# A change to a kernel

A Trainium2 kernel in Tile for eight cores. Each change is traced through the code before it is run; then its result is given, and at the end why.

## The inputs

From the reference program:

~~~python
kernel_name = 'mk_recurrent_d1_jaxref_r2_e43003'
_drawn_inputs = setup_float32
def setup_float32(seed: int=0):
    np.random.seed(seed)
    _w = jnp.asarray
    def _L0_attn_setup():
        import jax, jax.numpy as jnp
        import numpy as np
        B, C, L = (64, 256, 2048)
        key = jax.random.key(0)
        x = jax.random.normal(key, (B, C, L), dtype=jnp.float32)
        return {'x': x}
    _L0_attn_in = _L0_attn_setup()
    def _L0_ffn_setup():
        import jax, jax.numpy as jnp
        import numpy as np
        def sparsemax(z):
            E = z.shape[-1]
            z_sorted = -jnp.sort(-z, axis=-1)
            z_cum = jnp.cumsum(z_sorted, axis=-1)
            k = jnp.arange(1, E + 1, dtype=z.dtype)
            support = 1.0 + k * z_sorted > z_cum
            k_z = jnp.sum(support, axis=-1, keepdims=True)
            tau_sum = jnp.take_along_axis(z_cum, k_z.astype(jnp.int32) - 1, axis=-1)
            tau = (tau_sum - 1.0) / k_z.astype(z.dtype)
            return jnp.maximum(z - tau, 0.0)
        key = jax.random.key(0)
        ks = jax.random.split(key, 6)
        B, S, D_IN, D_OUT, E, R = (8, 1024, 2048, 2048, 8, 16)
        x = jax.random.normal(ks[0], (B, S, D_IN), dtype=jnp.float32)
        W_base = jax.random.normal(ks[1], (D_OUT, D_IN), dtype=jnp.float32) * D_IN ** (-0.5)
        b_base = jax.random.normal(ks[2], (D_OUT,), dtype=jnp.float32) * 0.01
        W_router = jax.random.normal(ks[3], (E, D_IN), dtype=jnp.float32) * D_IN ** (-0.5)
        b_router = jnp.zeros((E,), dtype=jnp.float32)
        lora_A = jax.random.normal(ks[4], (E, D_IN, R), dtype=jnp.float32) * D_IN ** (-0.5)
        lora_B = jnp.zeros((E, R, D_OUT), dtype=jnp.float32)
        return {'x': x, 'W_base': W_base, 'b_base': b_base, 'W_router': W_router, 'b_router': b_router, 'lora_A': lora_A, 'lora_B': lora_B}
    _L0_ffn_in = _L0_ffn_setup()
    _d = {'L0_attn_x': _L0_attn_in['x'], 'L0_ffn_W_base': _L0_ffn_in['W_base'], 'L0_ffn_b_base': _L0_ffn_in['b_base'], 'L0_ffn_W_router': _L0_ffn_in['W_router'], 'L0_ffn_b_router': _L0_ffn_in['b_router'], 'L0_ffn_lora_A': _L0_ffn_in['lora_A'], 'L0_ffn_lora_B': _L0_ffn_in['lora_B']}
    _x0 = _d['L0_attn_x']
    _d['L0_attn_x'] = jax.random.normal(jax.random.fold_in(jax.random.key(0), 1), (2, 2048, 2048), dtype=_x0.dtype)
    del _x0
    return _d
def setup_float32(seed=0):
    import zlib
    import numpy as np
    out = dict(_drawn_inputs(seed))
    spreads = {'L0_ffn_b_router': (0.0, 0.658), 'L0_ffn_lora_B': (0.0, 0.1)}
    factors = {'L0_ffn_b_base': 8.0}
    for name, (base, spread) in spreads.items():
        noise = np.random.default_rng([zlib.crc32(name.encode()), seed]).standard_normal(out[name].shape)
        drawn = base * np.exp(spread * noise) if base else spread * noise
        out[name] = jnp.asarray(drawn.astype(out[name].dtype))
    for name, factor in factors.items():
        out[name] = (out[name] * factor).astype(out[name].dtype)
    return out
def setup_inputs():
    return {k: jnp.asarray(v).astype(jnp.bfloat16) for k, v in setup_float32(0).items()}
~~~

## The kernel

This version passes the check below.

~~~python
from concourse import mybir, bass
from concourse.libnrt import PhysicalAddress, get_dma_mask_from_physical, logical_to_physical_core_id
BF = mybir.dt.bfloat16
F32 = mybir.dt.float32
I32 = mybir.dt.int32
ACT = mybir.ActivationFunctionType
ALU = mybir.AluOpType
AX = mybir.AxisListType
ET = mybir.EngineType
P = 128
D = 2048
KT = 16
NQ = 4
QW = 512
JW = 64
NT = 4
E = 8
R = 16
EPS = 1e-5
def input_shard_spec():
    return {"L0_attn_x": (None, ("core_a", "core_b", "hbm"), None)}
def kernel(tc, ins, outs):
    nc = tc.nc
    x_d = ins["L0_attn_x"]
    W_d = ins["L0_ffn_W_base"]
    b_d = ins["L0_ffn_b_base"]
    Wr_d = ins["L0_ffn_W_router"]
    br_d = ins["L0_ffn_b_router"]
    A_d = ins["L0_ffn_lora_A"]
    B_d = ins["L0_ffn_lora_B"]
    out = outs[0]
    out_v = out.rearrange("n (r ct p) (q c) -> n ct q p r c", r=8, ct=2, q=NQ)
    groups = [list(range(8))]
    class Pinned:
        def __init__(self, engine):
            self._engine = engine
        def __getattr__(self, name):
            call = getattr(self._engine, name)
            def issue(*args, **kwargs):
                return tc.keep_in_program_order(call(*args, **kwargs))
            return issue
    V, S, T, G, L = Pinned(nc.vector), Pinned(nc.scalar), Pinned(nc.tensor), Pinned(nc.gpsimd), Pinned(nc.sync)
    def last_on(engine):
        return next(i for i in reversed(nc.cur_bb.bb.instructions) if i.engine == engine)
    def gate(ins, dep):
        tc.add_manual_dep(
            ins.ins, dep.ins.name,
            mybir.DependencyInfo(mybir.DependencyClass.Sync, mybir.DependencyReason.DATA), reason="load order",
        )
    with (
        tc.sbuf_pool(name="const", bufs=1) as cp,
        tc.sbuf_pool(name="big", bufs=1) as big,
        tc.sbuf_pool(name="work", bufs=4) as wk,
        tc.sbuf_pool(name="small", bufs=1) as sm,
        tc.psum_pool(name="pt", bufs=2) as pt_pool,
        tc.psum_pool(name="ph", bufs=1) as ph_pool,
        tc.psum_pool(name="pg", bufs=1) as pg_pool,
        tc.psum_pool(name="pm", bufs=4) as pm_pool,
        tc.tile_pool(name="dram", bufs=1, space=bass.MemoryType.DRAM) as dp,
    ):
        idb = cp.tile([P, P], BF, name="idb")
        G.memset(idb[:], 1.0)
        G.affine_select(
            out=idb[:], in_=idb[:], pattern=[[-1, P]], base=0, channel_multiplier=1,
            compare_op=ALU.is_equal, fill=0.0,
        )
        idf = cp.tile([P, P], F32, name="idf")
        G.memset(idf[:], 1.0)
        G.affine_select(
            out=idf[:], in_=idf[:], pattern=[[-1, P]], base=0, channel_multiplier=1,
            compare_op=ALU.is_equal, fill=0.0,
        )
        nhalf = sm.tile([P, 1], F32, name="nhalf")
        G.memset(nhalf[:], -0.5)
        ones1 = sm.tile([P, 1], BF, name="ones1")
        V.memset(ones1[:], 1.0)
        smask = sm.tile([P, NT, E], F32, name="smask")
        V.memset(smask[:], 1.0)
        V.memset(smask[:, :, 0:1], 0.0)
        invk = sm.tile([P, NT, E], F32, name="invk")
        for e in range(E):
            V.memset(invk[:, :, e:e + 1], 1.0 / (e + 1))
        ones_r = sm.tile([1, P], BF, name="ones_r")
        V.memset(ones_r[:], 1.0)
        warm = sm.tile([P, 1], F32, name="warm")
        V.memset(warm[:], 0.0)
        epsq = sm.tile([P, 1], F32, name="epsq")
        V.memset(epsq[:], 0.25 * EPS)
        wz = sm.tile([P, QW], BF, name="wz")
        V.memset(wz[:], 0.0)
        pwarm = pg_pool.tile([P, QW], F32, name="pg")
        def spin(count):
            for _ in range(count):
                T.matmul(pwarm[:], wz[:, 0:P], wz[:], start=True, stop=True)
        sts = [sm.tile([P, 4, 6], F32, name=f"st{t}") for t in range(NT)]
        for t in (1, 2, 3):
            V.memset(sts[t][:, 3, 0:1], 512.0)
        ORDER = [0, 2, 1, 3]
        stage = big.tile([P, 2, D], BF, name="stage")
        land = big.tile([P, 3 * D], BF, name="land")
        w_nat = [stage[0:JW, 0, :], stage[0:JW, 1, :], land[0:JW, 2 * D:], land[JW:P, 2 * D:]]
        x_sb = [big.tile([P, D], BF, name=f"x{t}") for t in range(NT)]
        def load_x(q, t):
            n, ct = divmod(t, 2)
            return q.dma_start(out=x_sb[t][:], in_=x_d[n, ct * P:(ct + 1) * P, :])
        def load_w(eng, pid, q):
            return eng.dma_start(out=w_nat[q], in_=W_d[bass.ds(pid * JW + q * QW, JW), :])
        for h in range(2):
            L.dma_start(out=x_sb[0][:, h * 1024:(h + 1) * 1024], in_=x_d[0, 0:P, h * 1024:(h + 1) * 1024])
        apid = nc.scalar.partition_id()
        load_w(S, apid, 0)
        load_w(S, apid, 1)
        load_x(S, 2)
        S.activation(warm[:], warm[:], ACT.Abs_reciprocal_sqrt, bias=epsq[:], scale=0.25)
        pid = nc.sync.partition_id()
        a_nat = land[:, 0:D].rearrange("p (e k r) -> p e k r", e=E, k=KT)
        r_nat = sm.tile([P, E, KT], BF, name="r_nat")
        br_bc = sm.tile([P, E], BF, name="br_bc")
        wsend = [big.tile([P, KT, JW], BF, name=f"wsend{q}") for q in range(NQ)]
        wT = [big.tile([P, 8, KT, JW], BF, name=f"wT{q}") for q in range(NQ)]
        g_sb = sm.tile([P, 2 * KT], F32, name="g_sb")
        gall = sm.tile([P, 8, 2 * KT], F32, name="gall")
        NSB = 2
        rdr = [dp.tile([7, P, QW], BF, name=f"rdr{i}") for i in range(3)]
        rsb = [big.tile([P, 7, QW], BF, name=f"rsb{i}") for i in range(NSB)]
        xn = [big.tile([P, D], BF, name=f"xn{t}") for t in range(NT)]
        xT = big.tile([P, KT, NT * P], BF, name="xT")
        mvs = [sm.tile([P, 2], F32, name=f"mv{t}") for t in range(NT)]
        rst = [sm.tile([P, 1], F32, name=f"rst{t}") for t in range(NT)]
        sums = [sm.tile([P, 2], F32, name=f"sums{t}") for t in range(NT)]
        negm = [sm.tile([P, 1], F32, name=f"negm{t}") for t in range(NT)]
        def transposes(src):
            ps = [pt_pool.tile([P, 8, P], BF, name="pt") for half in range(2)]
            for half in range(2):
                for kk in range(8):
                    T.transpose(ps[half][:, kk, :], src[:, half * 8 + kk, :], idb[:])
            return ps
        def w_transpose(q, k0, k1, pool, name):
            ps = pool.tile([P, k1 - k0, JW], BF, name=name)
            src = w_nat[q].rearrange("p (d k) -> p k d", k=KT)
            for k in range(k0, k1):
                T.transpose(ps[:, k - k0, :], src[:, k, :], idb[0:JW, 0:JW])
            return ps
        def w_transpose23(half):
            src = land[:, 2 * D:].rearrange("p (d k) -> p k d", k=KT)
            ps = pt_pool.tile([P, 8, P], BF, name="pt")
            for kk in range(8):
                T.transpose(ps[:, kk, :], src[:, half * 8 + kk, :], idb[:])
            return ps
        def w_evac23(ps):
            for half in range(2):
                for q in (2, 3):
                    S.mul(wsend[q][:, half * 8:(half + 1) * 8, :], ps[half][:, :, (q - 2) * JW:(q - 1) * JW], 0.5)
        def w_evac(q, ps, base, cuts):
            for k0, k1 in zip(cuts, cuts[1:]):
                ev = S.mul(wsend[q][:, k0:k1, :], ps[:, k0 - base:k1 - base, :], 0.5)
            return ev
        def x_transpose(t):
            return transposes(xn[t][:].rearrange("p (d k) -> p k d", k=KT))
        def x_evac(t, ps, half, eng, k0=0, k1=8):
            dst = xT[:, half * 8 + k0:half * 8 + k1, t * P:(t + 1) * P]
            if eng is V:
                V.tensor_copy(out=dst, in_=ps[half][:, k0:k1, :])
            else:
                S.copy(out=dst, in_=ps[half][:, k0:k1, :])
        def bn(t, c):
            V.bn_stats(out=sts[t][:, c, :], in_=x_sb[t][:, c * 512:(c + 1) * 512])
        def bn_end(t, triples=8):
            V.bn_aggr(out=mvs[t][:], in_=sts[t][:].rearrange("p a b -> p (a b)")[:, 0:triples * 3])
            V.tensor_scalar(out=rst[t][:], in0=mvs[t][:, 1:2], scalar1=0.25, scalar2=0.25 * EPS, op0=ALU.mult, op1=ALU.add)
        def act_sum(t):
            S.activation(xn[t][:], x_sb[t][:], ACT.Copy, accum_out=sums[t][:, 0:1])
            S.mul(negm[t][:], sums[t][:, 0:1], -1.0 / D)
        def act_sq(t):
            S.activation(xn[t][:], x_sb[t][:], ACT.Square, bias=negm[t][:], accum_out=sums[t][:, 1:2])
        def act_end(t):
            V.tensor_scalar(out=mvs[t][:, 0:1], in0=negm[t][:], scalar1=-1.0, scalar2=None, op0=ALU.mult)
            V.tensor_scalar(out=rst[t][:], in0=sums[t][:, 1:2], scalar1=0.25 / D, scalar2=0.25 * EPS, op0=ALU.mult, op1=ALU.add)
        def rpow(t):
            G.tensor_tensor(out=rst[t][:], in0=rst[t][:], in1=nhalf[:], op=ALU.pow)
        def act_bn(t, c):
            cs = slice(c * 512, (c + 1) * 512)
            S.activation(xn[t][:, cs], x_sb[t][:, cs], ACT.Copy, scale=-1.0 / 512, accum_out=negm[t][:])
            S.activation(xn[t][:, cs], x_sb[t][:, cs], ACT.Square, bias=negm[t][:], accum_out=sts[t][:, c, 2:3])
            S.mul(sts[t][:, c, 1:2], negm[t][:], -1.0)
        def bn_end_act(t, triples=8):
            V.bn_aggr(out=mvs[t][:], in_=sts[t][:].rearrange("p a b -> p (a b)")[:, 0:triples * 3])
            S.activation(rst[t][:], mvs[t][:, 1:2], ACT.Abs_reciprocal_sqrt, bias=epsq[:], scale=0.25)
        def norm(t):
            for k in (slice(0, 8), slice(8, KT)):
                V.tensor_scalar(
                    out=xn[t][:].rearrange("p (d k) -> p d k", k=KT)[:, :, k], in0=x_sb[t][:].rearrange("p (d k) -> p d k", k=KT)[:, :, k],
                    scalar1=mvs[t][:, 0:1], scalar2=rst[t][:], op0=ALU.subtract, op1=ALU.mult,
                )
        h_sb = sm.tile([P, NT, E * R], F32, name="h_sb")
        z = sm.tile([P, NT, E], F32, name="z")
        zs = sm.tile([P, NT, E], F32, name="zs")
        zc = sm.tile([P, NT, E], F32, name="zc")
        tau = sm.tile([P, NT], F32, name="tau")
        wgt = sm.tile([P, NT, E], F32, name="wgt")
        hw = sm.tile([P, NT, E * R], BF, name="hw")
        hwT = cp.tile([P, NT, P], BF, name="hwT")
        acomb = cp.tile([P, KT, E * R + E], BF, name="acomb")
        def make_acomb():
            V.tensor_scalar(
                out=acomb[:, :, 0:E * R].rearrange("p k (e r) -> p k e r", e=E),
                in0=a_nat.rearrange("p e k r -> p k e r"), scalar1=0.5, scalar2=None, op0=ALU.mult,
            )
            V.tensor_scalar(
                out=acomb[:, :, E * R:], in0=r_nat[:].rearrange("p e k -> p k e"), scalar1=0.5, scalar2=None, op0=ALU.mult,
            )
        def lora_a(j):
            t = ORDER[j]
            ps = pg_pool.tile([P, E * R + E], F32, name="pg") if j == 1 else ph_pool.tile([P, E * R + E], F32, name="ph")
            for k in range(KT):
                T.matmul(ps[:], xT[:, k, t * P:(t + 1) * P], acomb[:, k, :], start=(k == 0), stop=(k == KT - 1))
            return ps
        def lora_evac(j, ps):
            V.tensor_copy(out=h_sb[:, j, :], in_=ps[:, 0:E * R])
            V.tensor_tensor(out=z[:, j, :], in0=ps[:, E * R:], in1=br_bc[:], op=ALU.add)
        def sparsemax(j0, j1):
            m = j1 - j0
            for j in range(j0, j1):
                V.max(out=zs[:, j, :], in_=z[:, j, :])
            sl = slice(j0, j1)
            V.tensor_tensor_scan(
                out=zc[:, sl].rearrange("p t e -> p (t e)"), data0=smask[:, sl].rearrange("p t e -> p (t e)"),
                data1=zs[:, sl].rearrange("p t e -> p (t e)"), initial=0.0, op0=ALU.mult, op1=ALU.add,
            )
            V.scalar_tensor_tensor(out=zc[:, sl], in0=zc[:, sl], scalar=-1.0, in1=invk[:, sl], op0=ALU.add, op1=ALU.mult)
            V.tensor_reduce(out=tau[:, sl], in_=zc[:, sl], axis=AX.X, op=ALU.max)
            V.tensor_tensor(out=wgt[:, sl], in0=z[:, sl], in1=tau[:, sl].unsqueeze(2).broadcast_to([P, m, E]), op=ALU.subtract)
            V.tensor_scalar(out=wgt[:, sl], in0=wgt[:, sl], scalar1=0.0, scalar2=None, op0=ALU.max)
            V.tensor_tensor(
                out=hw[:, sl].rearrange("p t (e r) -> p (t e) r", e=E),
                in0=h_sb[:, sl].rearrange("p t (e r) -> p (t e) r", e=E),
                in1=wgt[:, sl].rearrange("p t e -> p (t e)").unsqueeze(2).broadcast_to([P, m * E, R]),
                op=ALU.mult,
            )
        def hw_transpose(j0, j1):
            psh = pt_pool.tile([P, NT, P], BF, name="pt")
            for j in range(j0, j1):
                T.transpose(psh[:, j, :], hw[:, j, :], idb[:])
            V.tensor_copy(out=hwT[:, j0:j1], in_=psh[:, j0:j1, :])
        Dt = [big.tile([P, D], BF, name=f"D{ct}") for ct in range(2)]
        prods = {}
        def diff(ct):
            V.tensor_tensor(out=Dt[ct][:], in0=xn[2 + ct][:], in1=xn[ct][:], op=ALU.subtract)
        def prod(n, ct):
            prods[n, ct] = stage[:, n, :] if ct == 0 else land[:, n * D:(n + 1) * D]
            V.tensor_tensor(out=prods[n, ct], in0=xn[n * 2 + ct][:], in1=Dt[ct][:], op=ALU.mult)
        def main_w(ps, q, t, k0, k1, r0=0, r1=8, first=True):
            for k in range(k0, k1):
                T.matmul(
                    ps[:, r0 * JW:r1 * JW].rearrange("p (r j) -> p r j", r=r1 - r0), xT[:, k, t * P:(t + 1) * P],
                    wT[q][:, r0:r1, k, :], start=first and k == 0, stop=False,
                )
        def main_b(ps, q, t, r0=0, r1=8):
            T.matmul(
                ps[:, r0 * JW:r1 * JW], hwT[:, ORDER.index(t), :], B_sb[:, q * QW + r0 * JW:q * QW + r1 * JW],
                start=False, stop=True,
            )
        def pm():
            return pm_pool.tile([P, QW], F32, name="pm")
        def silu(ps, q, c0=0, c1=QW):
            f = wk.tile([P, QW], F32, name="f", bufs=3)
            V.tensor_tensor(out=f[:, c0:c1], in0=ps[:, c0:c1], in1=b_bc[:, q * QW + c0:q * QW + c1], op=ALU.add)
            g = wk.tile([P, QW], BF, name="g", bufs=5)
            S.activation(g[:, c0:c1], f[:, c0:c1], ACT.Silu)
            return g
        tsrc = [sm.tile([KT, 2], F32, name=f"tsrc{q}") for q in range(NQ)]
        tok = [sm.tile([KT, 8, 2], F32, name=f"tok{q}") for q in range(NQ)]
        qv = sm.tile([KT, 2, P], BF, name="qv")
        def q_bcast(q):
            qb = wk.tile([P, 2, QW], BF, name="qb", bufs=1)
            for n in range(2):
                ps = pt_pool.tile([P, QW], F32, name="pt")
                for kk in range(4):
                    T.matmul(ps[:, kk * P:(kk + 1) * P], idb[0:KT, q * 4 + kk:q * 4 + kk + 1].broadcast_to([KT, P]), qv[:, n, :], start=True, stop=True)
                S.copy(out=qb[:, n, :], in_=ps[:])
            return qb
        def make_s(q, t, qb):
            n, ct = divmod(t, 2)
            cs = slice(q * QW, (q + 1) * QW)
            pr = wk.tile([P, QW], BF, name="pr", bufs=2)
            V.tensor_tensor(out=pr[:], in0=qb[:, n, :], in1=Dt[ct][:, cs], op=ALU.mult)
            V.tensor_tensor(out=xn[t][:, cs], in0=xn[t][:, cs], in1=pr[:], op=ALU.add)
        def flat(q):
            return wT[q][:].rearrange("p r k j -> p (r k j)")
        def landing(i):
            q, j = divmod(i, NT)
            if q == 0:
                if j < 2:
                    return rsb[j], rsb[j][:]
                return rdr[j - 2], rdr[j - 2][:].rearrange("r p c -> p r c")
            half = j % 2
            if j < 2:
                return wT[q - 1], flat(q - 1)[:, half * 4096:half * 4096 + 7 * QW].rearrange("p (r c) -> p r c", r=7)
            if q == 3:
                return wT[0], flat(0)[:, half * 4096:half * 4096 + 7 * QW].rearrange("p (r c) -> p r c", r=7)
            if q == 2:
                return rsb[half], rsb[half][:]
            if half == 0:
                return land, land[:, 0:7 * QW].rearrange("p (r c) -> p r c", r=7)
            return rdr[2], rdr[2][:].rearrange("r p c -> p r c")
        sent = []
        def finish(cc, slots, q, t, g, c0=0, c1=QW, dest=None, local=None):
            n, ct = divmod(t, 2)
            part = c1 - c0 < QW
            o = wk.tile([P, QW // 2], BF, name="oh", bufs=6) if part else wk.tile([P, QW], BF, name="o", bufs=3)
            oc, cs = slice(c0, c1), slice(q * QW + c0, q * QW + c1)
            V.tensor_tensor(out=o[:], in0=g[:, oc], in1=xn[t][:, cs], op=ALU.mult)
            done = V.tensor_tensor(out=o[:], in0=o[:], in1=x_sb[t][:, cs], op=ALU.add)
            view = landing(q * NT + ORDER.index(t))[1][:, :, oc] if dest is None else dest
            cuts = {1: [1, 8], 2: [1, 7, 8], 3: [1, 3, 7, 8]}[len(slots)]
            parts = list(zip(cuts, cuts[1:], [cc.sems[i] for i in slots]))
            for arm in tc.SwitchCoreId([ET.Pool, ET.SP], n=128):
                r = arm.logical % 8
                root = PhysicalAddress.from_phys(logical_to_physical_core_id(arm.logical - r, arm.node_id_4))
                if r:
                    mask = get_dma_mask_from_physical(arm.pa.phys, root.phys)
                    low, c = 0, 0
                    for bit in range(16):
                        if mask >> bit & 1 and c < 8:
                            low |= 1 << bit
                            c += 1
                    cc.remote_dma(view[:, r - 1, :], o[:], remote_sem=next(s for lo, hi, s in parts if lo <= r < hi), pid=root.pnc, routing_id=root.rid, dma_engine_mask=low, local_sem=local)
                    if local is not None:
                        if o not in sent:
                            sent.append(o)
                        if len(slots) == 2:
                            cc.wait_inc(local, len(sent) * 8, acquire_for_writing=[b[:] for b in sent])
                else:
                    nc.sync.dma_start(out=out_v[n, ct, q, :, 0, oc], in_=o[:])
                    for lo, hi, arrived in parts:
                        cc.wait_inc(arrived, (hi - lo) * 8, acquire=[view[:, lo - 1:hi - 1, :]])
                        nc.sync.dma_start(out=out_v[n, ct, q, :, lo:hi, oc], in_=view[:, lo - 1:hi - 1, :])
            return done
        with tc.collective(
            replica_groups=groups,
            shared_outs=[b[:] for b in wT + rdr + rsb + tok + [gall, land]],
            sems=15,
        ) as cc:
            W0, W1, W23, G_SEM, CREDIT, TILE, LOCAL = (0, 2, 3, 4), 1, 14, 5, 6, 10, 13
            SLOT = [
                ((0,), (2,), (3,), (4,)), ((G_SEM,), (TILE,), (TILE + 1,), (TILE + 2,)),
                ((0,), (2,), (W1,), (CREDIT,)), ((G_SEM,),),
            ]
            SLOT_HALF = [(TILE,), (TILE + 1,), (3,), (4,), (CREDIT + 1, CREDIT + 2), (0, 2, TILE + 2)]
            def credit(q, release):
                for b in release:
                    V.memset(b, 0.0)
                V.memset(tsrc[q][:], 0.0)
                sem = cc.sems[CREDIT + q]
                with tc.issue_after(last_on(ET.Pool)):
                    inc = cc.remote_dma_broadcast_einops(tok[q][:], tsrc[q][:], remote_sem=sem, repeat="R p f -> S p R f")
                return sem, inc, tok[q]
            def take(c):
                cc.wait_inc(c[0], c[1], acquire=[c[2][:]], block_collective=True)
            owed = {}
            def gather(dst, src, sem, buf, wait=True):
                with tc.issue_after(last_on(ET.Pool)):
                    inc = cc.remote_dma_broadcast_einops(dst, src, remote_sem=sem, repeat="R p f -> S p R f")
                owed[sem] = owed.get(sem, 0) + inc
                if wait:
                    cc.wait_inc(sem, owed[sem], acquire=[buf])
            def gather_w(q, k0=0, k1=KT, sem=None, wait=False):
                dst = wT[q][:, :, k0:k1, :]
                gather(
                    dst.rearrange("p r k j -> p r (k j)"), wsend[q][:, k0:k1, :].rearrange("p k j -> p (k j)"),
                    cc.sems[sem], dst, wait,
                )
            spin(7)
            wa = w_transpose(0, 0, 4, pt_pool, "pt")
            wb = w_transpose(0, 4, KT, pt_pool, "pt")
            w_evac(0, wa, 0, (0, 4))
            for c in range(4):
                bn(0, c)
            bn_end_act(0)
            w_ev = w_evac(0, wb, 4, (4, 8, KT))
            for i in range(4):
                gather_w(0, i * 4, i * 4 + 4, W0[i], wait=True)
            b_bc = cp.tile([P, D], BF, name="b_bc")
            B_sb = cp.tile([P, D], BF, name="B_sb")
            gate(load_x(L, 1), w_ev)
            L.dma_start(out=a_nat, in_=A_d.rearrange("e (p k) r -> p e k r", p=P))
            L.dma_start(out=r_nat[:], in_=Wr_d.rearrange("e (p k) -> p e k", p=P))
            L.dma_start(out=br_bc[:], in_=br_d[:].unsqueeze(0).broadcast_to([P, E]))
            load_x(L, 3)
            L.dma_start(
                out=land[:, 2 * D:], in_=W_d.rearrange("(q c) d -> q c d", q=NQ)[2:4, bass.ds(pid * JW, JW), :],
            )
            L.dma_start(out=B_sb[:], in_=B_d.rearrange("e r o -> (e r) o"))
            L.dma_start(out=b_bc[:], in_=b_d[:].unsqueeze(0).broadcast_to([P, D]))
            w1 = w_transpose(1, 0, KT, ph_pool, "ph")
            spin(1)
            act_bn(2, 3)
            norm(0)
            x0 = x_transpose(0)
            spin(1)
            bn(2, 0)
            x_evac(0, x0, 0, V, 0, 4)
            x_evac(0, x0, 0, S, 4, 8)
            bn(2, 1)
            bn(2, 2)
            bn_end_act(2, 7)
            x_evac(0, x0, 1, S)
            norm(2)
            w_evac(1, w1, 0, (0, 8, KT))
            p00 = pm()
            main_w(p00, 0, 0, 0, 8)
            x2 = x_transpose(2)
            x_evac(2, x2, 0, V)
            x_evac(2, x2, 1, S)
            diff(0)
            prod(0, 0)
            main_w(p00, 0, 0, 8, KT)
            gather_w(1, 0, KT, W1, wait=True)
            act_bn(1, 3)
            for c in range(3):
                bn(1, c)
            bn_end_act(1, 7)
            S.activation(warm[:], warm[:], ACT.Silu)
            norm(1)
            make_acomb()
            p02 = pm()
            main_w(p02, 0, 2, 0, KT)
            act_bn(3, 3)
            bn(3, 0)
            x1 = x_transpose(1)
            x_evac(1, x1, 0, V)
            x_evac(1, x1, 1, S)
            l0 = lora_a(0)
            bn(3, 1)
            lora_evac(0, l0)
            bn(3, 2)
            bn_end(3, 7)
            rpow(3)
            prod(1, 0)
            wt0 = w_transpose23(0)
            lora_evac(1, lora_a(1))
            wt1 = w_transpose23(1)
            w_evac23([wt0, wt1])
            gather_w(2, 0, 12, W23)
            norm(3)
            diff(1)
            lora_evac(2, lora_a(2))
            p01 = pm()
            main_w(p01, 0, 1, 0, 4)
            x3 = x_transpose(3)
            x_evac(3, x3, 0, S)
            x_evac(3, x3, 1, S)
            prod(0, 1)
            V.tensor_tensor(out=prods[0, 0], in0=prods[0, 0], in1=prods[0, 1], op=ALU.add)
            prod(1, 1)
            V.tensor_tensor(out=prods[1, 0], in0=prods[1, 0], in1=prods[1, 1], op=ALU.add)
            sparsemax(0, 3)
            psg = pg_pool.tile([P, 2, KT], F32, name="pg")
            def gram(n):
                for k in range(KT):
                    T.matmul(psg[:, n, k:k + 1], prods[n, 0][:, k * P:(k + 1) * P], ones1[:], start=True, stop=True)
            main_w(p01, 0, 1, 4, KT)
            gram(0)
            l3 = lora_a(3)
            p03 = pm()
            main_w(p03, 0, 3, 0, 2)
            gram(1)
            S.copy(out=g_sb[:], in_=psg[:].rearrange("p n k -> p (n k)"))
            gather(gall[:], g_sb[:], cc.sems[G_SEM], gall[:])
            gather_w(2, 12, KT, W23)
            gather_w(3, 0, KT, W23)
            cc.wait_inc(cc.sems[W23], owed[cc.sems[W23]], acquire=[wT[2][:], wT[3][:]])
            lora_evac(3, l3)
            main_w(p03, 0, 3, 2, 7)
            hw_transpose(0, 3)
            main_w(p03, 0, 3, 7, 9)
            gs = sm.tile([P, 2 * KT], F32, name="gs")
            V.tensor_reduce(out=gs[:], in_=gall[:].rearrange("p r f -> p f r"), axis=AX.X, op=ALU.add)
            main_b(p00, 0, 0)
            main_b(p02, 0, 2)
            psgt = pg_pool.tile([KT, 2, P], F32, name="pg")
            for n in range(2):
                T.transpose(psgt[:, n, :], gs[:, n * KT:(n + 1) * KT], idf[:])
            gt = sm.tile([KT, 2 * P], F32, name="gt")
            S.activation(gt[:], psgt[:].rearrange("k n f -> k (n f)"), ACT.Tanh, scale=0.125 / (D ** 0.5))
            sparsemax(3, 4)
            for n in range(2):
                V.tensor_scalar(
                    out=qv[:, n, :], in0=gt[:, n * P:(n + 1) * P], scalar1=0.25, scalar2=0.25 if n == 0 else -0.25,
                    op0=ALU.mult, op1=ALU.add,
                )
            q_dr = dp.tile([2, D], BF, name="q_dr")
            L.dma_start(out=q_dr[:].rearrange("n (k f) -> k n f", k=KT), in_=qv[:])
            L.dma_start(out=stage[:, 0:2, QW:], in_=q_dr[:, QW:].unsqueeze(0).broadcast_to([P, 2, D - QW]))
            main_b(p01, 0, 1)
            main_w(p03, 0, 3, 9, 12)
            hw_transpose(3, 4)
            qb = q_bcast(0)
            g00 = silu(p00, 0)
            main_w(p03, 0, 3, 12, KT)
            main_b(p03, 0, 3)
            g02 = silu(p02, 0)
            def put(j, t, g):
                make_s(0, t, qb)
                finish(cc, SLOT[0][j], 0, t, g)
            put(0, 0, g00)
            g01 = silu(p01, 0)
            put(1, 2, g02)
            g03 = silu(p03, 0)
            c = credit(0, [])
            put(2, 1, g01)
            put(3, 3, g03)
            for q in range(1, NQ):
                qb = stage[:, 0:2, q * QW:(q + 1) * QW]
                take(c)
                for j, t in enumerate(ORDER):
                    ps = pm()
                    if (q, j) == (NQ - 1, NT - 2):
                        take(c)
                    if q == NQ - 1 and j >= NT - 3:
                        for half in range(2):
                            i = (j - NT + 3) * 2 + half
                            c0, c1 = half * QW // 2, (half + 1) * QW // 2
                            if half:
                                ps = pm()
                            if i == 5:
                                T.matmul(ps[:, c0:c1], ones_r[:], b_bc[0:1, q * QW + c0:q * QW + c1], start=True, stop=False)
                            main_w(ps, q, t, 0, KT, half * 4, half * 4 + 4, first=i < 5)
                            main_b(ps, q, t, half * 4, half * 4 + 4)
                            if half == 0:
                                make_s(q, t, qb)
                            if i == 5:
                                g = wk.tile([P, QW], BF, name="g", bufs=5)
                                S.activation(g[:, c0:c1], ps[:, c0:c1], ACT.Silu)
                            else:
                                g = silu(ps, q, c0, c1)
                            flat_at = (flat(2)[:, 4096:], flat(2)[:, 6144:], flat(0), flat(0)[:, 4096:], land, flat(1))[i]
                            finish(
                                cc, SLOT_HALF[i], q, t, g, c0, c1,
                                flat_at[:, 0:7 * QW // 2].rearrange("p (r c) -> p r c", r=7), cc.sems[LOCAL] if i < 5 else None,
                            )
                        continue
                    main_w(ps, q, t, 0, KT)
                    main_b(ps, q, t)
                    make_s(q, t, qb)
                    g = silu(ps, q)
                    if j == NT - 1:
                        c = credit(q, {0: [], 1: [r[0:1, 0, 0:2] for r in rsb], 2: [wT[0][0:1, 0, 0, 0:2], wT[0][0:1, 4, 0, 0:2], land[0:1, 0:2]]}[q])
                    finish(cc, SLOT[q][j], q, t, g)
                    if (q, j) == (NQ - 1, 0):
                        c = credit(q, [wT[0][0:1, 0, 0, 0:2], wT[0][0:1, 4, 0, 0:2], land[0:1, 0:2], wT[1][0:1, 0, 0, 0:2], wT[1][0:1, 4, 0, 0:2]])
~~~

## The check

Each version is built for the chip and then run in the instruction-level simulator with its race detector on. The run must end, and the outputs must be finite and agree with the reference within bounds. A version can fail by a data race, a semaphore race, a deadlock, NaN or inf, wrong values, a read of memory that it has not written, or a refusal by the build. The simulator fills memory that was never written with NaN and refuses most reads of bytes that still belong to an earlier tile. Tile gives a tile its slot at its first write; tiles of one tag take their slots in the order in which the code first writes them, while other ready work may be reordered; a deadlock over slots is found when the kernel is built.

## Change 1, to the kernel above

~~~diff
--- before.py
+++ after.py
@@ -290,9 +290,9 @@
         def landing(i):
             q, j = divmod(i, NT)
             if q == 0:
-                if j < 2:
-                    return rsb[j], rsb[j][:]
-                return rdr[j - 2], rdr[j - 2][:].rearrange("r p c -> p r c")
+                if j >= 2:
+                    return rsb[j - 2], rsb[j - 2][:]
+                return rdr[j], rdr[j][:].rearrange("r p c -> p r c")
             half = j % 2
             if j < 2:
                 return wT[q - 1], flat(q - 1)[:, half * 4096:half * 4096 + 7 * QW].rearrange("p (r c) -> p r c", r=7)
@@ -339,22 +339,23 @@
         with tc.collective(
             replica_groups=groups,
             shared_outs=[b[:] for b in wT + rdr + rsb + tok + [gall, land]],
-            sems=15,
+            sems=13,
         ) as cc:
-            W0, W1, W23, G_SEM, CREDIT, TILE, LOCAL = (0, 2, 3, 4), 1, 14, 5, 6, 10, 13
+            W0, W1, W23, G_SEM, CREDIT, TILE, LOCAL = (0, 2, 3, 4), 1, 12, 5, (6, 7, 1, 12), 8, 11
             SLOT = [
                 ((0,), (2,), (3,), (4,)), ((G_SEM,), (TILE,), (TILE + 1,), (TILE + 2,)),
-                ((0,), (2,), (W1,), (CREDIT,)), ((G_SEM,),),
+                ((0,), (2,), (3,), (4,)), ((CREDIT[0],),),
             ]
-            SLOT_HALF = [(TILE,), (TILE + 1,), (3,), (4,), (CREDIT + 1, CREDIT + 2), (0, 2, TILE + 2)]
+            SLOT_HALF = [(G_SEM,), (TILE,), (TILE + 1,), (TILE + 2,), (0, 2), (CREDIT[1], W1, 3)]
             def credit(q, release):
                 for b in release:
                     V.memset(b, 0.0)
                 V.memset(tsrc[q][:], 0.0)
-                sem = cc.sems[CREDIT + q]
+                sem = cc.sems[CREDIT[q]]
                 with tc.issue_after(last_on(ET.Pool)):
                     inc = cc.remote_dma_broadcast_einops(tok[q][:], tsrc[q][:], remote_sem=sem, repeat="R p f -> S p R f")
-                return sem, inc, tok[q]
+                owed[sem] = owed.get(sem, 0) + inc
+                return sem, owed[sem], tok[q]
             def take(c):
                 cc.wait_inc(c[0], c[1], acquire=[c[2][:]], block_collective=True)
             owed = {}
@@ -548,4 +549,4 @@
                         c = credit(q, {0: [], 1: [r[0:1, 0, 0:2] for r in rsb], 2: [wT[0][0:1, 0, 0, 0:2], wT[0][0:1, 4, 0, 0:2], land[0:1, 0:2]]}[q])
                     finish(cc, SLOT[q][j], q, t, g)
                     if (q, j) == (NQ - 1, 0):
-                        c = credit(q, [wT[0][0:1, 0, 0, 0:2], wT[0][0:1, 4, 0, 0:2], land[0:1, 0:2], wT[1][0:1, 0, 0, 0:2], wT[1][0:1, 4, 0, 0:2]])
+                        c = credit(q, [wT[0][0:1, 0, 0, 0:2], wT[0][0:1, 4, 0, 0:2], land[0:1, 0:2], wT[1][0:1, 0, 0, 0:2], wT[1][0:1, 4, 0, 0:2], rsb[0][0:1, 0, 0:2]])
~~~

### Trace

1. Hunks, in order.
 - `landing`: for q=0, positions 0 and 1 now land in `rdr[0]`, `rdr[1]` (DRAM), and positions 2 and 3 in `rsb[0]`, `rsb[1]` (SBUF).
 - `sems=13`, with the constants renumbered: `W23` 14→12, `CREDIT` becomes the tuple (6, 7, 1, 12), `TILE` 10→8, `LOCAL` 13→11.
 - `SLOT`: the q=2 row is 0, 2, 3, 4; q=3 position 0 uses semaphore 6.
 - `SLOT_HALF`: 5; 8; 9; 10; (0, 2); (7, 1, 3).
 - `credit`: indexes `CREDIT[q]`, adds its `inc` to `owed[sem]` and returns `owed[sem]` in place of `inc`.
 - Last `credit` (q=3): one more release, `rsb[0][0:1, 0, 0:2]`.

2. Index range. The largest indices used are `W23` = 12 and `CREDIT[3]` = 12, with `LOCAL` = 11 and `TILE + 2` = 10. `sems=13` gives 0..12, so nothing is out of range.

3. Landing shapes. `rdr` tiles are `[7, P, QW]`, rearranged `"r p c -> p r c"`; `rsb` tiles are `[P, 7, QW]`. Both give a `[128, 7, 512]` view, and both lists are in `shared_outs`. There are three `rdr` tiles, so index 0 or 1 is legal, and `rsb` has `NSB = 2`. `rdr[2]` stays with q=1 position 3. Closed.

4. Does the new q=0 landing collide with q=2 positions 2 and 3, which use `rsb[0]` and `rsb[1]`? `credit(1, ...)` runs `V.memset(b, 0.0)` on a corner of both `rsb` tiles. On the root, that write must follow the sync-queue DMAs that read those tiles out, and those follow the waits on semaphores 3 and 4. `take(c)` at the start of q=2 waits for this credit. The reuse of the bytes is ordered.

5. Are semaphores 0, 2, 3, 4 safe to reuse at q=2? The root issues its q=0 waits in order 0, 2, 3, 4 on the sync engine. The memsets of step 4 require the reads after waits 3 and 4, and waits 0 and 2 stand earlier on that queue. So every root wait of q=0 has been met before credit 1 leaves. With the old landing the memsets covered only positions 0 and 1; the swap covers the newly reused 3 and 4.

6. q=3 position 0 on semaphore 6: its earlier use is credit 0, taken on every core at the start of q=1, long before. The q=1 row on 5, 8, 9, 10: 5 was the gram gather, waited with `owed`; 8..10 are fresh. Closed.

7. Halves. Pieces 0, 1, 2 reuse 5, 8, 9, last used by q=1 positions 0..2. Credit 2 releases `wT[0]` at both halves and `land`, which are exactly those three landings. Piece 3 reuses 10 after credit 3, whose `wT[1]` releases come after the root's q=2 reads and therefore after the wait on 10. Piece 4 uses 0 and 2, covered by the `wT[1]` releases. Piece 5 uses 7 (credit 1, taken), 1 (credit 2) and 3, whose q=2 wait is covered by the added `rsb[0]` release. The slot assignment is consistent.

8. What does `cc.wait_inc(sem, n)` count: a total since the start, or an amount since the last wait? Follow semaphore 0 on the root in the printed code. `gather_w(0, 0, 4, W0[0], wait=True)` waits for `owed[0]`, one gather's `inc`. Then `finish` at q=0 position 0 waits `(8 - 1) * 8 = 56`. Then q=2 position 0 waits 56 again on the same semaphore. Under a total, the second 56 would be met by q=0's arrivals and order nothing for the landing in `wT[1]`. Those 56 arrivals come afresh each time, 7 senders at 8 each. Only the relative reading makes the code order its landings: each wait asks for that many further increments.

9. Is `owed` itself relative-safe in the kernel before the change? `W0` entries, `W1` and `G_SEM` are each gathered once and waited once. `W23` gets three gathers (`gather_w(2, 0, 12)`, `gather_w(2, 12, KT)`, `gather_w(3, 0, KT)`) and one wait for the sum. Nothing subtracts from `owed` after a wait, but no entry was waited twice, so it did not matter.

10. Now the credits, using `owed[sem] = owed.get(sem, 0) + inc` and `return sem, owed[sem], tok[q]`.
 - credit 0, semaphore 6: no earlier entry, so it returns `inc`. Take at q=1 passes.
 - credit 1, semaphore 7: likewise. Take at q=2 passes.
 - credit 2, semaphore 1: `gather_w(1, 0, KT, W1, wait=True)` left `owed[1]` equal to that gather's increment, call it a. The credit returns a + inc.
 - credit 3, semaphore 12: three gathers left 3a-like in `owed[12]`; it returns that plus `inc`.

11. Can the take of credit 2 be met? It stands at the start of q=3 and asks for a + inc on semaphore 1. The first a was already used by the gather's wait, which every core ran. After that, semaphore 1 receives only the token broadcast, worth `inc`, since the q=2 row no longer uses `W1`.

12. Could any later increment on semaphore 1 make up the shortfall? The only other user is piece 5, `(CREDIT[1], W1, 3)`, for senders 3..6. Those sends are traced after the take on every core, the take is marked `block_collective=True`, and they go to the root only. A non-root core gets nothing more on semaphore 1 from those sends. Reordering elsewhere cannot supply it. So all eight cores wait at q=3's `take(c)`.

13. If the builder instead treated the amount as a total, step 10 would be right, but then step 8's second wait of 56 would be empty, which the passing kernel contradicts. The body of `wait_inc` is not printed; the verdict rests on those uses. The Trainium skill's page on debugging hangs names an unsatisfiable set of semaphore waits as a usual cause of a kernel-level hang, which is this shape.

14. The remaining piece, the added `rsb[0]` release: a two-element bf16 memset on the vector engine over `[0:1, 0, 0:2]`, the same form as the q=1 release. It is legal and is ordered after the q=2 read of `rsb[0]`.

15. Weighing. The buffers and semaphore slots hold together, including the swapped landing and the extra release. The fault is the accumulated amount: credit 2 on semaphore 1 waits again for increments already consumed by the W1 gather, on every schedule. Credit 3 on semaphore 12 repeats it but is never reached. The forecast is that the run stops with all cores waiting at the start of q=3.

Verdict before the run: it deadlocks (chance of passing: 10 in 100).

### Result

The version deadlocked.

~~~text
concourse.bass_interp.DeadlockException: Deadlock detected!
 Core 6 deadlocked waiting for Sem124 (DMAHOSTGEN1_88), sem=72 is_ge 80 in instruction I-25976
 Core 6 deadlocked waiting for Sem102 (collective_1_88), sem=32 is_ge 48 in instruction I-15602
~~~

## Trying a fix

Steps 10 to 12 found this fault. On core 6, collective_1 stands at 32: 16 from the `W1` gather and 16 from credit 2. The returned `owed[sem]` of 32 on top of the 16 already waited makes 48. The credit must announce only its own `inc`; semaphore 12 needs the same.

~~~diff
--- before.py
+++ after.py
@@ -355,6 +355,5 @@
                 with tc.issue_after(last_on(ET.Pool)):
                     inc = cc.remote_dma_broadcast_einops(tok[q][:], tsrc[q][:], remote_sem=sem, repeat="R p f -> S p R f")
-                owed[sem] = owed.get(sem, 0) + inc
-                return sem, owed[sem], tok[q]
+                return sem, inc, tok[q]
             def take(c):
                 cc.wait_inc(c[0], c[1], acquire=[c[2][:]], block_collective=True)
~~~

Credit 2 then asks for 16 more on semaphore 1, reaching 48 - 16 = 32, and credit 3 for 16 more on semaphore 12 after the 48 of its gathers; both arrive. The risk is a race on reused slots that the hang hid. Slots 0 and 2 at q=2, and 10 in the halves, rest on the root's sync queue order before a released buffer; the others from q=1 on are covered by releases or taken credits. A pass is likely. Chance of passing: 85 in 100.

The patched version passed the check.

The passing run confirms that the credits on semaphores 1 and 12 can be met when each announces only its own `inc`, and it found no race in the swapped landings; the patched version was not run on a chip. The patch cures the fault. It gives up only the credit's entry in `owed`, which no later gather reads, and adds no order. The added `rsb[0]` release was not tested alone.

## Why change 1 failed

Each `wait_inc` declares a further gain on its semaphore, not a running total: a settled fact of the tools. Before the change, each credit counted on `CREDIT + q`, a semaphore that no gather used, and returned `inc`. A chip's Pool engine would wait for the same missing count; the Trainium skill's page on debugging hangs lists unsatisfiable semaphore waits as a cause of hangs (not run).

The trace in hindsight. Steps 8 to 12 decided it: further gains in place of totals, then the excess on semaphore 1.

Step 5 is false in "The root issues its q=0 waits in order 0, 2, 3, 4 on the sync engine" and in "waits 0 and 2 stand earlier on that queue": those `wait_inc` calls issue nothing, and on that queue it is the DMAs reading the acquired views that wait. Its order still holds through those DMAs on the sync queue. Step 11 is false in "the gather's wait, which every core ran": that call only declared 16. Step 15 repeats this in "increments already consumed by the W1 gather": nothing is consumed, and the first 16 stay in the semaphore's count. The shortfall stands regardless.

Step 13's doubt between total and further gain is settled for the latter. The lines printed name only core 6; that all eight cores stop rests on the count of steps 10 to 12, which is the same on each core.

To carry over. When a wait is moved onto a semaphore that already has declared counts, pass `wait_inc` only the further gain. Then sum all amounts declared up to that wait against all increments that can arrive without the wait being met first.
